# A change to a kernel

A Trainium2 kernel in raw Bass. Each change is traced through the code before it is run; then its result is given, and at the end why.

## The inputs

The reference program's inputs, by name, type and shape:

~~~text
x: float32 [8, 256, 256]
ctx_2048: float32 [8, 64, 256]
mask_Bx1xSxS2_ff0: float32 [8, 1, 256, 64]
mask_BxS2_ik0: int32 [8, 64]
L0_xattn_Wq: float32 [256, 256]
L0_xattn_bq: float32 [256]
L0_xattn_Wk: float32 [256, 64]
L0_xattn_bk: float32 [64]
L0_xattn_Wv: float32 [256, 64]
L0_xattn_bv: float32 [64]
L0_xattn_Wo: float32 [256, 256]
L0_xattn_bo: float32 [256]
L0_xattn_gamma: float32 [256]
L0_xattn_beta: float32 [256]
L1_xattn_q_w: float32 [256, 256]
L1_xattn_q_b: float32 [256]
L1_xattn_kv_w: float32 [256, 512]
L1_xattn_kv_b: float32 [512]
L1_xattn_out_w: float32 [256, 256]
L1_xattn_out_b: float32 [256]
L1_xattn_postnorm_w: float32 [256]
L1_xattn_mlp_w1: float32 [256, 1024]
L1_xattn_mlp_b1: float32 [1024]
L1_xattn_mlp_w2: float32 [1024, 256]
L1_xattn_mlp_b2: float32 [256]
L2_xattn_w_q: float32 [256, 256]
L2_xattn_w_k: float32 [256, 256]
L2_xattn_w_v: float32 [256, 256]
L2_xattn_w_o: float32 [256, 256]
L2_xattn_alpha: float32 []
L3_xattn_ln1_scale: float32 [256]
L3_xattn_ln1_offset: float32 [256]
L3_xattn_wq1: float32 [256, 2048]
L3_xattn_bq1: float32 [2048]
L3_xattn_wk1: float32 [256, 2048]
L3_xattn_bk1: float32 [2048]
L3_xattn_wv1: float32 [256, 2048]
L3_xattn_bv1: float32 [2048]
L3_xattn_wo1: float32 [2048, 256]
L3_xattn_bo1: float32 [256]
L3_xattn_bias_k1: float32 [1, 1, 16, 128]
L3_xattn_bias_v1: float32 [1, 1, 16, 128]
L3_xattn_ln2_scale: float32 [256]
L3_xattn_ln2_offset: float32 [256]
L3_xattn_wq2: float32 [256, 2048]
L3_xattn_bq2: float32 [2048]
L3_xattn_wk2: float32 [256, 2048]
L3_xattn_bk2: float32 [2048]
L3_xattn_wv2: float32 [256, 2048]
L3_xattn_bv2: float32 [2048]
L3_xattn_wo2: float32 [2048, 256]
L3_xattn_bo2: float32 [256]
L3_xattn_bias_k2: float32 [1, 1, 16, 128]
L3_xattn_bias_v2: float32 [1, 1, 16, 128]
L3_xattn_ln_mlp_scale: float32 [256]
L3_xattn_ln_mlp_offset: float32 [256]
L3_xattn_w_fc1: float32 [256, 1024]
L3_xattn_b_fc1: float32 [1024]
L3_xattn_w_fc2: float32 [1024, 256]
L3_xattn_b_fc2: float32 [256]
~~~

## The kernel

This version passes the check below. Parts that the changes do not touch are left out, as marked.

~~~python
from contextlib import ExitStack
import numpy as np
import concourse.bass as bass
from concourse import mybir
F32 = mybir.dt.float32
I32 = mybir.dt.int32
F32R = mybir.dt.float32r
BF16 = mybir.dt.bfloat16
ALU = mybir.AluOpType
ACT = mybir.ActivationFunctionType
X = mybir.AxisListType.X
PARTS = ((0, 0), (0, 1), (1, 0))
# ... lines 13 to 18 left out
P = 128
D = 256
KT = D // P
B = 8
S = 256
SC = 64
QT_B = S // P
NQ = B * QT_B
T = B * S
# ... lines 28 to 33 left out
QUADS, PIECES, UNITS = H1 // 4, 5, 2 * H1
# ... lines 35 to 39 left out
FT = F // P
CH = 512
NCH = T // CH
QC = CH // P
# ... lines 44 to 50 left out
PARTS3 = 2
CONST = dict(ident=(0, P), quarter=(128, 4), parity=(132, 2), half=(134, 2), minus_half=(136, 1))
# ... lines 53 to 67 left out
        self.sem, self.steps, self.per, self.k = sem(name), list(steps), len(steps), 0
# ... lines 69 to 79 left out
class Tally:
    def __init__(self, sem, name, per, owned):
        self.sem, self.per, self.seed = sem(name), per, per + 1
        owned.append(self)
    def at(self, i, k=0):
        return i * self.per + (k + 1 + self.seed)
    def end(self, iterations):
        return self.at(iterations, -1)
class LaterTally(Tally):
    def __init__(self, earlier, iterations, per):
        self.sem, self.per, self.seed = earlier.sem, per, earlier.end(iterations)
# ... lines 91 to 95 left out
def build(nc, io, out):
    ctx = ExitStack()
    with ctx:
# ... lines 99 to 102 left out
        ps = ctx.enter_context(nc.psum_tensor("ps", [P, 8, 512], F32))
# ... lines 104 to 112 left out
        ident = cst[:, 0:P]
# ... lines 114 to 130 left out
        xT = sb("xT", [P, KT, T], where=early)
        nT = sb("nT", [P, KT, T], where=early)
# ... lines 133 to 250 left out
        xc3 = sb("xc3", [P, KT, CH], where=fin)
        hnm = [sb(f"hnm{t}", [P, D], where=fin) for t in range(2)]
        stm = sb("stm", [P, 6], where=fin)
        mvm = [sb(f"mvm{t}", [P, 4], where=fin) for t in range(QC)]
# ... lines 255 to 289 left out
        EM = [mlp_counts(E1, B, up=("scores", FT), down=("heads", QC), turned=("heads_back", QC))]
        AM = [mlp_counts(A1, B, gelu=("weights", FT), h_high=("heads", FT), xc=("heads_turned", QC), wa_high=("q_high", 4))]
        DM = [mlp_counts(D1t, B, h_low=("maxima", FT),
                         stats=("heads", QC), mean=("mean", QC), eps=("normed", QC), normed=("max_low", QC))]
        DM[0].update(tallies("mlp1_dve", own_dve, wa_low=4, x_high=1, wb_high=4))
        DM[0].update(mlp_counts(G1, B, first=("k_ctx_rest", QC), rows=("k_ctx_mid", QC)))
        GM = [mlp_counts(G1, B, x_low=("q_low", 1), wb_low=("k_low", 4), root=("root", QC), xb=("bias", QC))]
        for of, steps in ((EM, dict(up=FT, down=QC, turned=QC)), (AM, dict(gelu=FT, h_high=FT, xc=QC, wa_high=4)),
                          (DM, dict(h_low=FT, wa_low=4, wb_high=4, x_high=1, stats=QC, mean=QC, eps=QC, normed=QC, first=QC, rows=QC)),
                          (GM, dict(x_low=1, wb_low=4, root=QC, xb=QC))):
            turns = lambda k: 1 if k in ("wa_high", "wa_low", "wb_high", "wb_low") else NCH
            of.append({k: LaterTally(of[0][k], turns(k) if k not in ("turned", "xc", "stats", "mean", "eps", "normed", "root") else 0, per)
                       for k, per in steps.items()})
        AM[1]["wb_high"] = Tally(sem, "mlp3_act_wb_high", 4, own_act)
        GM[1]["wa_low"] = Tally(sem, "mlp3_pool_wa_low", 4, own_pool)
        E2 = mlp_counts(E1, B, keys=("q", 1), keys_q=("k", 1), values=("v", 1), values_out=("max_turned", 2), turned=("pieces", 1),
                        scores=("heads_turned", 1), weights_turned=("projected", 1), out=("normed_turned", 1))
        A2 = mlp_counts(A1, B, keys=("q", 1), keys_q=("k", 1), values=("k_high", 1), values_out=("v", 2), turned=("max_high", 1),
# ... lines 308 to 319 left out
        D3t = tallies("attn_dve", own_dve, normed_low=2, stats=2, mean=2, eps=2, normed=2, max=2, floor=2, shifted=2, sum=2, inverse=2, rows=2)
        A3 = tallies("attn_act", own_act, g_high=KT, normed=2, weights=2, copied_a=2, copied_b=2)
        G3 = tallies("attn_pool", own_pool, g_low=KT, root=2, bias=2, weights=2)
        def in_parts(t, a, b, k):
            return t.at(a * (B - PARTS3) + b - PARTS3, k)
        def attn_end(t, a):
            return t.end((a + 1) * B)
        FEED = 8
        def feed(a, i, k):
            s = 2 * i + k - FEED
# ... lines 330 to 336 stand in the diff
            return out
        def settle(eng):
            eng.nop(nofuse=True)
        q_parts = nc.dram_tensor("q_parts", (B, 3 * KT, P, S), BF16, kind="Internal").ap()
        k_parts = nc.dram_tensor("k_parts", (B, 3 * KT, P, KEYS1), BF16, kind="Internal").ap()
        x_rows = io["x"].rearrange("b (t p) d -> p (b t) d", p=P)
        out_rows = out.rearrange("b (t p) d -> p (b t) d", p=P)
        block = ctx.enter_context(nc.Block())
        PER_UNIT, PER_TILE = "TVBCOEM", "SAHPNYXRG"
        def steps0(order, last=None):
# ... lines 347 to 354 left out
        SLOT = ("U U k h K U U V U U Q U q U P U P U N U P U n P U P U B0 U P U B1 b0 U P P U V b1 U P U P P U P U T U t P U P P "
                "U U J h h U P U V j U U W w P U U P r m V M P P h").split()
        assert [SLOT.count(x) for x in "UPVh"] == [UNITS, QUADS * PIECES, QUADS, QUADS]
        OF_BATCH = dict(U=1, P=0, Q=3, K=3, W=1, T=-1, J=-1, N=-2, M=1, q=3, k=3, w=1, t=-1, j=-1, n=-2, m=1, r=-1,
# ... lines 359 to 364 left out
        def slot(n):
            out = []
            order = SLOT_FIRST if n == SLOTS[0] else SLOT
            for at, step in enumerate(order):
                k = order[:at].count(step)
# ... lines 370 to 384 left out
        def start2(k):
            ahead = k - (NQ - 2 * QC)
            return STEPS2 * (k // QC + 1) + (1, 4, 7, 9)[k % QC] if ahead < 0 else STEPS2 * (NCH - 1) + LAST2[ahead]
        def step2(i, h):
            if i == 0:
                return [(move, h // 12) for move in PREP2.get(h, "")]
            at = STEPS2 * i + h
            tiles = range(NQ) if i >= NCH - 1 else reversed(range(NQ))
            return [(move, k) for k in tiles for move in TILE2.get(at - start2(k), "")]
# ... lines 394 to 396 left out
        def _(sp):
# ... lines 398 to 404 left out
            sp.dma_start(xT[:, :, S:T], io["xT"][:, :, S:T]).then_inc(dma_xT, 16)
# ... lines 406 to 410 left out
            def wait(t, i, k=0):
                sp.wait_ge(t.sem, t.at(i, k))
                settle(sp)
# ... lines 414 to 487 left out
            for i in range(NCH):
                for t in range(QC):
                    wait(DM[1]["rows"], i, t)
                    sp.dma_start(out_rows[:, i * QC + t, :], xr[:, i * QC + t, :]).then_inc(dma_out, 16)
            sp.wait_ge(dma_out, 16 * NQ)
        @block.tensor
        def _(pe):
            mm, tr = nc.tensor.matmul, nc.tensor.transpose
# ... lines 496 to 508 left out
            def wait(t, i, k=0):
                pe.wait_ge(t.sem, t.at(i, k))
# ... lines 511 to 544 left out
            def turn0(i, u):
                wait(A0["weights"], i, u)
                wait(A0["high"], i, u - 1)
                for half, name in ((0, "a"), (1, "b")):
                    if half:
                        wait(A0["heads_out"], i, u - 1)
                    for n in range(4):
                        blk = 4 * half + n
                        last = tr(ps[:, 4 + half, n * P:(n + 1) * P], p0[u][:, blk * P:(blk + 1) * P], ident)
# ... lines 554 to 563 left out
            def heads0(i, k):
# ... lines 565 to 567 left out
                for c in range(2):
                    last = tr(ps[:, 6, (2 * (k % 2) + c) * P:(2 * (k % 2) + c + 1) * P], oT0[k % 2][:, c * P:(c + 1) * P], ident)
                last.then_inc(E0["heads"].sem, 1)
            def normed_turned0(i, c):
# ... lines 572 to 576 left out
                for kt in range(KT):
                    last = tr(ps[:, 7, kt * P:(kt + 1) * P], xn0[c][:, kt * P:(kt + 1) * P], ident)
                last.then_inc(E0["normed_turned"].sem, 1)
            def heads_turned0(i, c):
# ... lines 581 to 584 left out
                for kt in range(KT):
                    last = tr(ps[:, 7, kt * P:(kt + 1) * P], ao0[:, kt * P:(kt + 1) * P], ident)
# ... lines 587 to 592 left out
            def project1(i, name, bank):
                for half in range(2):
                    for kt in range(KT):
# ... lines 596 to 598 left out
                        last = mm(ps[:, bank, half * S:(half + 1) * S], lhs, rhs, start=kt == 0, stop=kt == KT - 1)
# ... lines 600 to 615 left out
            for step, i, k in steps0("T1 N-2 S2 V1 H-1 P-1 B0 B1 T2 S3 V2 N-1 T3 H0 V3 P0 T4 Q2 B2 V4 B3"):
# ... lines 617 to 629 left out
                elif step == "T":
# ... lines 631 to 653 left out
                elif step == "N":
# ... lines 655 to 665 left out
            def piece1(i, p):
# ... lines 667 to 672 left out
                bank, q, k = 2 + (QUADS * PIECES * i + p) % 3, qs1[i % 3], ks1[i % 3]
                if r < 4:
                    h = 4 * g + r
                    for c in range(2):
                        last = mm(ps[:, bank, c * S:(c + 1) * S], k[:, h, c * P:(c + 1) * P], q[:, h, :], start=True, stop=True)
                else:
                    for h in range(4 * g, 4 * g + 4):
                        e, c = context_place(h)
                        last = mm(ps[HALF * e:HALF * (e + 1), bank, c * S:(c + 1) * S], k[:, h, S:KEYS1], q[:, h, :],
# ... lines 682 to 696 left out
            def heads_back1(i, t):
                wait(A1["heads"], i, QUADS - 1)
                for g in range(QUADS):
                    last = tr(ps[:, 6 + t, g * P:(g + 1) * P], oT1[:, g, t * P:(t + 1) * P], ident)
                last.then_inc(E1["heads_back"].sem, 1)
            def turn_rows1(step, rows, bank):
                for kt in range(KT):
                    for t in range(QT_B):
                        last = tr(ps[:, bank, (QT_B * kt + t) * P:(QT_B * kt + t + 1) * P], rows[:, t, kt * P:(kt + 1) * P], ident)
                last.then_inc(E1[step].sem, 1)
            def projected1(i):
                wait(A1["heads_turned"], i)
                for t in range(QT_B):
                    for kt in range(KT):
                        last = mm(ps[:, 6, t * D:(t + 1) * D], aoT1[:, kt, t * P:(t + 1) * P], wt(w1, W1, "wo")[:, kt, :],
                                  start=kt == 0, stop=kt == KT - 1)
                last.then_inc(E1["projected"].sem, 1)
            def maxima_turned1(i):
                wait(A1["v"], i)
# ... lines 716 to 727 stand in the diff
                    wait(*((A2["weights_turned"], D2["rows"])[f], (i - 1) * QC - 1))
                wait(AM[m]["gelu"], i, f - 2)
                if f == 0:
                    wait(DM[m]["x_high"], i)
                    wait(GM[m]["x_low"], i)
                if i == 0 and f % 2 == 0:
                    wait(AM[m]["wa_high"], 0, f // 2)
                    wait((GM if m else DM)[m]["wa_low"], 0, f // 2)
                for n, (a, b) in enumerate(PARTS):
# ... lines 737 to 740 left out
            def move2(move, k):
# ... lines 742 to 766 left out
                elif move == "X":
                    wait(DM[0]["rows"], k // QC, k % QC)
                    wait(A2["turned"], k - 1)
                    if k == 0:
                        wait(A2["values_out"], 0, 1)
                    for kt in range(KT):
                        last = tr(ps[:, 6, kt * P:(kt + 1) * P], xr[:, k, kt * P:(kt + 1) * P], ident)
                    last.then_inc(E2["turned"].sem, 1)
                elif move == "S":
                    wait(A2["turned"], k)
# ... lines 777 to 781 left out
                elif move == "T":
                    wait(A2["weights"], k)
                    wait(A2["weights_turned"], k - 1)
                    wait(AM[0]["gelu"], min(k // QC + 1, NCH - 1), FT - 1)
                    tr(ps[0:SC, 0, 0:P], p2[k % 2][:, :], ident).then_inc(E2["weights_turned"].sem, 1)
# ... lines 787 to 790 left out
            def mlp_down(m, w, i, first):
                tiles = (first, first + 1)
                for t in tiles:
                    wait(DM[m]["rows"], i, t - QC)
                for f in range(FT):
                    if first == 0:
                        wait(DM[m]["h_low"], i, f)
                    if i == 0 and first == 0 and f % 2 == 0:
                        wait((AM if m else DM)[m]["wb_high"], 0, f // 2)
# ... lines 800 to 809 left out
            def mlp_products(m, w, done=0):
                for i in range(NCH):
                    for f in range(0 if i else done, FT):
                        mlp_up(m, w, i, f)
                        if m and i == 0 and f == 1:
                            pe.wait_ge(D3t["rows"].sem, attn_end(D3t["rows"], 1))
                            pe.wait_ge(A3["copied_b"].sem, attn_end(A3["copied_b"], 1))
                        if m and i + 1 < NCH and FT - QC <= f:
                            mlp_turn(i + 1, f - (FT - QC))
                    for t in range(0, QC, 2):
                        mlp_down(m, w, i, t)
            for n in SLOTS:
                for move, i, k in slot(n):
# ... lines 823 to 843 left out
                    elif move == "N":
# ... lines 845 to 862 left out
                    elif move == "T":
# ... lines 864 to 877 left out
                    elif move[:2] == "0N":
# ... lines 879 to 883 left out
                    if n == B and move == "T":
# ... lines 885 to 888 left out
                    elif n == B + 1 and move == "N":
                        mlp_up(0, m1, 0, 3)
            pe.wait_ge(A1["normed_turned"].sem, A1["normed_turned"].end(B))
            pe.wait_ge(D1t["normed"].sem, D1t["normed"].end(B))
# ... lines 893 to 897 left out
            def head_own(m, name, bank):
# ... lines 899 to 901 left out
                for n, (a, b) in enumerate(PARTS):
                    for kt in range(KT):
                        last = mm(ps[:, bank, :], head_weights(m, a)["w" + name[0]][:, kt, :], cp3[b][:, kt, :],
# ... lines 905 to 928 left out
            def first_normed(a, k):
                wait(D3t["normed"], a * B, k)
                for kt in range(KT):
                    last = tr(ps[:, 2 * k, kt * P:(kt + 1) * P], hn[k][:, kt * P:(kt + 1) * P], ident)
                last.then_inc(E3["normed"].sem, 1)
# ... lines 934 to 962 left out
                        head_scores(m)
            def attend(a):
                def wait(t, i, k):
                    pe.wait_ge(t.sem, t.at(i, k + a * B * t.per))
                def turn_normed(i, k, first=False):
                    wait(D3t["normed"], i, k)
                    wait(A3["normed"], i, k - 1)
                    if i + (k - 1) // 2 >= PARTS3:
                        pe.wait_ge(D3t["normed_low"].sem, in_parts(D3t["normed_low"], a, i + (k - 1) // 2, (k - 1) % 2))
# ... lines 972 to 981 stand in the diff
                def scores(i, k):
                    t, b = k % 2, i + k // 2
                    wait(A3["normed"], i, k)
                    wait(D3t["shifted"], i, k - 2)
                    if b >= PARTS3:
                        pe.wait_ge(D3t["normed_low"].sem, in_parts(D3t["normed_low"], a, b, t))
                        pe.wait_ge(G3["g_low"].sem, in_parts(G3["g_low"], a, b, KT - 1))
                        for c in range(2):
                            for n, (p, q) in enumerate(PARTS):
                                for kt in range(KT):
                                    last = mm(ps[:, 2 * t + c, :], hs3[:, t, p, kt, :], gs3[:, kt, b if q else b - PARTS3, c * 512:(c + 1) * 512],
                                              start=n == 0 and kt == 0, stop=n == len(PARTS) - 1 and kt == KT - 1)
                    for c in range(0 if b >= PARTS3 else 2):
# ... lines 995 to 998 left out
                def turn(i, k):
# ... lines 1000 to 1002 left out
                    for half, name in ((0, "a"), (1, "b")):
                        wait(A3[f"copied_{name}"], i, k - 1)
                        for n in range(4):
                            blk = 4 * half + n
                            last = tr(ps[:, 4 + half, n * P:(n + 1) * P], p[:, blk * P:(blk + 1) * P], ident)
                        last.then_inc(E3[f"turned_{name}"].sem, 1)
                def rows_out(i, k, half):
                    o = ps[:, 7, 0:D]
                    wait(A3["copied_" + "ab"[half]], i, k)
                    if half == 0:
                        wait(D3t["rows"], i, k - 1)
# ... lines 1014 to 1017 left out
                        last.then_inc(E3["out"].sem, 1)
                def batch(i, left=NQ):
                    for k in range(2):
                        if k + 2 < left:
                            scores(i, k + 2)
                        turn(i, k)
                        if k + 3 < left:
                            turn_normed(i, k + 3)
                        rows_out(i, k, 0)
# ... lines 1027 to 1036 stand in the diff
                pe.wait_ge(DH["small"].sem, DH["small"].end(a + 1))
                scores(0, 1)
                for i in range(B - 2):
                    batch(i)
                batch(B - 2, left=4)
                batch(B - 1, left=2)
            for a in range(2):
                if a:
                    pe.wait_ge(D3t["rows"].sem, attn_end(D3t["rows"], 0))
                    pe.wait_ge(A3["copied_b"].sem, attn_end(A3["copied_b"], 0))
# ... lines 1047 to 1049 left out
            pe.wait_ge(D3t["shifted"].sem, attn_end(D3t["shifted"], 1))
            mlp_products(1, m3)
        @block.scalar
        def _(act):
            def copy(o, x, bias=0.0, scale=1.0):
                return nc.scalar.activation(o, x, ACT.Identity, bias=bias, scale=scale)
# ... lines 1056 to 1059 left out
            def wait(t, i, k=0):
                act.wait_ge(t.sem, t.at(i, k))
            act.dma_start(mask0[:, :, :], io["mask0"].rearrange("b o (t p) k -> p (b o t) k", p=P)).then_inc(dma_m, 16)
            act.wait_ge(dma_k, 32)
            copy(ri0[:, 0:1], const("parity"))
            def keys_ctx1():
                act.wait_ge(dma_xT, 16)
                wait(E1["k_ctx"], 0)
                for mt in range(KT):
                    last = copy(tc1[:, mt, :], ps[:, 4 + mt, :], bias=pvec("L1_bk", mt))
                last.then_inc(A1["k_ctx"].sem, 1)
            def keys_ctx_high1():
                wait(A1["k_ctx"], 0)
                copy(pc1[:, 0, :, :], tc1[:, :, :]).then_inc(A1["k_ctx_high"].sem, 1)
            def keys_rest0():
                act.wait_ge(pdv.sem, pdv.now(0, "k0"))
                for j in range(4):
                    last = copy(kbd[:, 1, 1:B, j * SC:(j + 1) * SC], ps[:, 5, SC:].rearrange("p (b k) -> p b k", k=SC),
                                bk0[:, 1, j:j + 1], const("quarter", j))
                last.then_inc(act_k0_rest, 1)
            def queries0(i):
                wait(E0["q"], i)
                wait(E0["scores"], i, -1)
                for mt in range(KT):
                    last = copy(qp0[0][:, mt, :], ps[:, 7, mt * S:(mt + 1) * S], bias=pvec("L0_bq", mt))
                last.then_inc(A0["q_high"].sem, 1)
            def own1(i, kind, bank):
# ... lines 1087 to 1089 left out
                for mt in range(KT):
                    last = copy(t1[kind][:, mt, :], ps[:, bank, mt * S:(mt + 1) * S], bias=pvec(f"L1_b{kind}", mt))
# ... lines 1092 to 1095 left out
                copy(pt1[kind][i % 2][:, 0, :, :], t1[kind][:, :, :]).then_inc(A1[f"{kind}_high"].sem, 1)
# ... lines 1097 to 1099 left out
            def turned0(i, u):
                wait(E0["values"], i, u - 2)
                for half, name in ((0, "a"), (1, "b")):
                    wait(E0[f"turned_{name}"], i, u)
                    last = copy(pT0[u % 2][:, 4 * half:4 * half + 4, :], ps[:, 4 + half, :].rearrange("p (k n) -> p k n", k=4))
                last.then_inc(A0["high"].sem, 1)
            def heads_out0(i, u):
                wait(E0["values"], i, u)
                wait(E0["heads"], i, u - 2)
                copy(oT0[u % 2][:, :], ps[:, 5, 0:2 * P]).then_inc(A0["heads_out"].sem, 1)
            def normed0(i, c):
# ... lines 1111 to 1113 left out
                copy(xn0[c][:, :], y0[c][:, :], mv0[c][:, 1:2], mv0[c][:, 3:4]).then_inc(A0["normalised"].sem, 1)
            def normed_columns0(i, c):
                wait(E0["normed_turned"], i, c)
                for kt in range(KT):
                    last = copy(xT[:, kt, bass.ds(i * S + c * P, P)], ps[:, 7, kt * P:(kt + 1) * P],
                                pvec("L0_beta", kt), pvec("L0_gamma", kt))
                last.then_inc(A0["normed_turned"].sem, 1)
            def heads_columns0(i, c):
                wait(E0["heads_turned"], i, c)
                wait(E0["projected"], i, c - 1)
                for kt in range(KT):
                    last = copy(aoT0[:, kt, :], ps[:, 7, kt * P:(kt + 1) * P], bias=pvec("L0_bv", kt))
                last.then_inc(A0["heads_turned"].sem, 1)
            for step, i, k in steps0("Q1 O0 R-2 C1 N-2 H-1 O1 E2 C2 R-1 E3 O2 N-1 C3 H0 E4 O3 E5 C4"):
# ... lines 1128 to 1144 left out
                elif step == "N":
# ... lines 1146 to 1157 left out
            def heads1(i, g):
# ... lines 1159 to 1161 left out
                copy(oT1[:, g, :], ps[:, 5, 0:S]).then_inc(A1["heads"].sem, 1)
            def columns1(step, i, bank, o, **scaled):
                wait(E1[step], i)
                for kt in range(KT):
                    last = copy(o(kt), ps[:, bank, kt * S:(kt + 1) * S], **{name: pvec(v, kt) for name, v in scaled.items()})
                last.then_inc(A1[step].sem, 1)
            def values1(i):
# ... lines 1169 to 1173 left out
                copy(vt1[i % 2][:, 0:2, :, 0:D1], ps[:, 7, :].rearrange("p (t h d) -> p t h d", t=QT_B, h=H1)
                     ).then_inc(A1["v"].sem, 1)
            def values_ctx1(half):
                act.wait_ge(ppe.sem, ppe.now(0, ("v1a", "v1b")[half]))
                bank = (4, 2)[half]
                for e in range(2):
                    o = vc1[:, half * B // 2:(half + 1) * B // 2, :, 0:D1].rearrange("p b (g e r) d -> p (b g) e r d", e=2, r=2)[:, :, e]
                    last = copy(o, ps[:, bank:bank + 2, :].rearrange("p k (g e r d) -> p (k g) e r d", e=2, r=2, d=D1)[:, :, e],
                                scale=const("half", e))
                last.then_inc(act_v1, 1)
            def maxima_high1(i):
                wait(E1["max_turned"], i)
# ... lines 1186 to 1196 stand in the diff
                if move in "kv":
                    step = "keys" if move == "k" else "values"
                    wait(E2[step], 0)
                    for mt in range(KT):
                        last = copy(t2[:, mt, :], ps[:, 6 + mt, :])
                    last.then_inc(A2[step].sem, 1)
                elif move == "q":
                    wait(E2["keys_q"], 0)
                    for mt in range(KT):
                        last = copy(k2[:, mt, :, :], ps[:, 6 + mt, :].rearrange("p (b k) -> p b k", b=B))
                    last.then_inc(A2["keys_q"].sem, 1)
                elif move == "w":
                    wait(E2["values_out"], 0, k)
                    copy(v2[:, 4 * k:4 * k + 4, :].rearrange("p b n -> p (b n)"), ps[0:SC, 6:8, :].rearrange("p k n -> p (k n)"),
                         scale=alpha[0:SC, :]).then_inc(A2["values_out"].sem, 1)
                elif move == "x":
                    wait(E2["turned"], k)
                    wait(E2["scores"], k - 2)
                    copy(x2T[k % 2][:, :, :], ps[:, 6, 0:D].rearrange("p (k n) -> p k n", k=KT)
                         ).then_inc(A2["turned"].sem, 1)
# ... lines 1217 to 1222 left out
                elif move == "c":
                    wait(E2["weights_turned"], k)
                    wait(E2["out"], k - 2)
                    copy(pT2[k % 2][:, :], ps[0:SC, 0, 0:P]).then_inc(A2["weights_turned"].sem, 1)
            def mlp_weights(m, w, n):
                cols = slice(n * F // 4, (n + 1) * F // 4)
                copy(w["wa"][0][:, :, cols], w["raw_a"][:, :, cols]).then_inc(AM[m]["wa_high"].sem, 1)
            def mlp_down_high(n):
                f = slice(2 * n, 2 * n + 2)
                copy(m3["wb"][:, f, 0, :], m3["raw_b"][:, f, :]).then_inc(AM[1]["wb_high"].sem, 1)
            def mlp_hidden(m, w, i, f, func):
                wait(EM[m]["up"], i, f)
                wait(DM[m]["h_low"], i, f - 2)
                nc.scalar.activation(w["hf"][f % 2][:, :], ps[:, f % 2, :], func, bias=fvec(m, f)
                                     ).then_inc(AM[m]["gelu"].sem, 1)
                wait(EM[m]["down"], i, -1)
                wait(AM[m]["gelu"], i, f)
                copy(w["h"][0][:, f, :], w["hf"][f % 2][:, :]).then_inc(AM[m]["h_high"].sem, 1)
            def mlp_gelu(m, w, func, done=0):
                for i in range(NCH):
                    for f in range(0 if i else done, FT):
                        mlp_hidden(m, w, i, f, func)
                        if m and i + 1 < NCH and FT - QC <= f:
                            mlp_columns(i + 1, f - (FT - QC))
# ... lines 1247 to 1253 left out
            def rounded(m, part):
# ... lines 1255 to 1259 left out
                copy(wh3[m % 2][:, cols], bun[m % BUNS][:, cols]).then_inc(AH["rounded"].sem, 1)
            def own_high(m, name, bank, column, o):
                wait(EH[name], m)
                wait(DH["differences"], m)
                copy(o[:, :], ps[:, bank, :], bias=db3[m % 2][:, column:column + 1]).then_inc(AH["own_high"].sem, 1)
            def head_scores(m):
                h = m % H3
                wait(EH["scores"], m)
                for mt in range(KT):
                    last = copy(g3[:, mt, :, h * SC:(h + 1) * SC], ps[:, 4 + mt, :].rearrange("p (b k) -> p b k", b=B))
                last.then_inc(AH["scores"].sem, 1)
            def head_out(m):
                h, t = m % H3, m % 2
                wait(EH["out"], m)
                copy(v3[HALF * t:HALF * (t + 1), 0:B:2, h // 2, :], ps[0:HALF, 6:8, :].rearrange("p k (c n) -> p (k c) n", c=2)
                     ).then_inc(AH["out"].sem, 1)
            def context_high(a):
                copy(cp3[0][:, :, :], cT[:, :, :]).then_inc(AH["ctx_high"].sem, 1)
            for n in SLOTS:
                for move, i, k in slot(n):
# ... lines 1280 to 1307 left out
                    elif move[:2] == "0N":
# ... lines 1309 to 1321 left out
            act.wait_ge(D1t["normed"].sem, D1t["normed"].end(B))
# ... lines 1323 to 1332 left out
            def first_normed(a, k):
                wait(E3["normed"], a * B, k)
                copy(hT[k][:, :, :], ps[:, 2 * k, 0:D].rearrange("p (k n) -> p k n", k=KT)).then_inc(A3["normed"].sem, 1)
# ... lines 1336 to 1356 left out
            def attend(a):
                def wait(t, i, k):
                    act.wait_ge(t.sem, t.at(i, k + a * B * t.per))
                def normed(i, k):
                    wait(E3["normed"], i, k)
                    wait(E3["scores"], i, k - 2)
                    o = hs3[:, k % 2, 0, :, :] if i + k // 2 >= PARTS3 else hT[k % 2][:, :, :]
                    copy(o, ps[:, 6, 0:D].rearrange("p (k n) -> p k n", k=KT)).then_inc(A3["normed"].sem, 1)
                def weights(i, k):
                    wait(D3t["shifted"], i, k)
                    exp(p3[k % 2][:, :, :], p3[k % 2][:, :, :], scale=SCALE3).then_inc(A3["weights"].sem, 1)
                def g_high(b, kt):
                    wait(E3["scores"], b - PARTS3, 1)
                    copy(gs3[:, kt, b - PARTS3, :], g3[:, kt, b, :]).then_inc(A3["g_high"].sem, 1)
                def copied(i, k):
                    wait(E3["out"], i, k - 1)
                    for half, name in ((0, "a"), (1, "b")):
                        wait(E3[f"turned_{name}"], i, k)
                        copy(pT3[half][:, :, :], ps[:, 4 + half, :].rearrange("p (k n) -> p k n", k=4)
                             ).then_inc(A3[f"copied_{name}"].sem, 1)
                def batch(i, left=NQ, first=False):
                    for k in range(2):
                        copied(i, k)
                        if first and k == 0:
# ... lines 1381 to 1389 stand in the diff
                            g_high(i + k + PARTS3, 1 - k)
# ... lines 1391 to 1397 stand in the diff
                                act.wait_ge(dma_m3, 32)
                                act.wait_ge(E3["scores"].sem, E3["scores"].at(B + 3, 1))
                                mlp_weights(1, m3, n)
                            elif move == "C":
                                mlp_down_high(n)
                normed(0, 2)
                weights(0, 0)
                g_high(PARTS3, 0)
                batch(0, first=True)
                for i in range(1, B - 2):
                    batch(i)
                batch(B - 2, left=4)
                batch(B - 1, left=2)
# ... lines 1411 to 1419 left out
        def _(dve):
# ... lines 1421 to 1457 left out
            def wait(t, i, k=0):
                dve.wait_ge(t.sem, t.at(i, k))
            def own(t, i, k, ins):
                ins.then_inc(t.sem, 1)
                dve.wait_ge(t.sem, t.at(i, k))
# ... lines 1463 to 1477 left out
            def maxima0(i, u):
                wait(D0t["masked"], i, u)
                v.tensor_reduce(mx0[u][:, :], p0[u][:, :].rearrange("p (h k) -> p h k", k=SC), X, ALU.max
# ... lines 1481 to 1493 left out
                                ).then_inc(D0t["normed"].sem, 1)
# ... lines 1495 to 1512 left out
            for step, i, k in steps0("N-2 Q1 H-1 A2 M4 Y-1 H0 N-1 M5 A3 M6 Y0 M7"):
# ... lines 1514 to 1533 left out
                elif step == "N":
                    normed0(i, k)
            def maxima1(i, u):
# ... lines 1537 to 1540 left out
                v.tensor_reduce(nm1[i % 2][:, t, h:h + 1], ps[:, u % 2, 0:KEYS1], X, ALU.max, negate=True
# ... lines 1542 to 1565 left out
                last.then_inc(D1t["normed"].sem, 1)
# ... lines 1567 to 1569 left out
            def mlp_stats(i, t):
                rows, mv = xr[:, i * QC + t, :], mvm[t]
# ... lines 1572 to 1576 left out
            def mlp_normed(i, t):
                mv = mvm[t]
                wait(GM[1]["root"], i, t)
                wait(EM[1]["turned"], i, t - 2)
                v.tensor_scalar(hnm[t % 2][:, :], xr[:, i * QC + t, :], mv[:, 0:1], mv[:, 3:4], ALU.subtract, ALU.mult
                                ).then_inc(DM[1]["normed"].sem, 1)
            def mlp_input_high(m, w, i):
                if m:
                    wait(AM[1]["xc"], i, QC - 1)
                wait(EM[m]["up"], i - 1, -1)
                x = xc3[:, :, :] if m else nT[:, :, i * CH:(i + 1) * CH]
                v.tensor_copy(w["x"][i % 2][0][:, :, :], x).then_inc(DM[m]["x_high"].sem, 1)
            def move2(move, k):
                sm = sm2[k % 2]
                if move == "m":
# ... lines 1592 to 1594 left out
                    own(D2["maxima"], k, 0, v.tensor_reduce(sm[:, 3:4], ps[:, 7, 0:SC], X, ALU.max, negate=True))
                    v.tensor_scalar(sm[:, 0:1], sm[:, 3:4], SCALE2, None, ALU.mult).then_inc(D2["shift"].sem, 1)
                elif move == "s":
                    wait(A2["weights"], k)
                    own(D2["sum"], k, 0, v.tensor_reduce(sm[:, 1:2], p2[k % 2][:, :], X, ALU.add))
# ... lines 1600 to 1604 left out
            def mlp_up_low(m, w, n):
                cols = slice(n * F // 4, (n + 1) * F // 4)
                wait(AM[m]["wa_high"], 0, n)
# ... lines 1608 to 1612 left out
            def mlp_hidden_low(m, w, i, f):
                wait(AM[m]["h_high"], i, f)
                v.tensor_tensor(w["h"][1][:, f, :], w["hf"][f % 2][:, :], w["h"][0][:, f, :].bitcast(F32), ALU.subtract
                                ).then_inc(DM[m]["h_low"].sem, 1)
            def mlp_rows(m, w, done=0):
                for i in range(NCH):
                    for f in range(0 if i else done, FT):
                        mlp_hidden_low(m, w, i, f)
                        if m and i + 1 < NCH and 2 <= f < 2 + QC:
                            mlp_normed(i + 1, f - 2)
                        if m and i == 0 and f < QC:
# ... lines 1624 to 1626 left out
                    for t in range(QC):
# ... lines 1628 to 1636 left out
                        rows = xr[:, i * QC + t, :]
# ... lines 1638 to 1643 left out
            def own_low(m, name, k, bank, parts):
                wait(AH["own_high"], m, k)
                v.scalar_tensor_tensor(parts[1][:, :], ps[:, bank, :], db3[m % 2][:, k:k + 1], parts[0][:, :].bitcast(F32),
# ... lines 1647 to 1745 left out
            def attend(a):
                def wait(t, i, k):
                    dve.wait_ge(t.sem, t.at(i, k + a * B * t.per))
                def own3(name, i, k, ins):
                    ins.then_inc(D3t[name].sem, 1)
                    wait(D3t[name], i, k)
                def rows(i, k):
                    return xr[:, bass.ds(2 * i + k, 1), :].rearrange("p o n -> p (o n)")
                def stats(i, k):
# ... lines 1755 to 1759 left out
                    v.tensor_scalar(mv[:, 2:3], mv[:, 1:2], EPS3, None, ALU.add).then_inc(D3t["eps"].sem, 1)
                def normed(i, k):
# ... lines 1762 to 1764 left out
                    v.tensor_scalar(hn[k % 2][:, 1:D], rows(i, k)[:, 1:D], mv[:, 0:1], mv[:, 3:4], ALU.subtract, ALU.mult
                                    ).then_inc(D3t["normed"].sem, 1)
                def shifted(i, k):
# ... lines 1768 to 1770 left out
                    own3("max", i, k, v.tensor_reduce(mx3[t][:, :, 0], sc, X, ALU.max, negate=True))
                    wait(G3["weights"], i, k - 2)
                    own3("floor", i, k, v.tensor_reduce(p3[t][:, :, SC], mx3[t][:, :, :], X, ALU.min))
                    v.tensor_tensor(p3[t][:, :, 0:SC], sc, p3[t][:, :, SC:SC + 1].broadcast_to([P, H3, SC]), ALU.add
                                    ).then_inc(D3t["shifted"].sem, 1)
                def inverse(i, k):
                    t = k % 2
                    wait(A3["weights"], i, k)
                    wait(G3["weights"], i, k - 2)
                    own3("sum", i, k, v.tensor_reduce(sm3[t][:, :], p3[t][:, :, :], X, ALU.add))
                    v.reciprocal(sm3[t][:, :], sm3[t][:, :]).then_inc(D3t["inverse"].sem, 1)
                def normed_low(i, k):
                    t = k % 2
                    wait(A3["normed"], i, k)
                    v.tensor_tensor(hs3[:, t, 1, :, :], ps[:, 6, 0:D].rearrange("p (k n) -> p k n", k=KT),
                                    hs3[:, t, 0, :, :].bitcast(F32), ALU.subtract).then_inc(D3t["normed_low"].sem, 1)
                def residual(i, k):
                    wait(E3["out"], i, k)
                    wait(G3["bias"], i, k)
                    v.tensor_tensor(rows(i, k), ps[:, 7, 0:D], rows(i, k), ALU.add).then_inc(D3t["rows"].sem, 1)
                def batch(i, left=NQ):
                    for k in range(2):
                        if k + 4 < left:
# ... lines 1794 to 1806 stand in the diff
                        if a == 0 and (i, k) == (B - 3, 1):
                            dve.wait_ge(dma_ln, 32)
                            head_columns(H3)
                        for move, t in feed(a, i, k):
                            if move == "N":
                                mlp_stats(0, t)
                def early(left):
                    if left == -7:
                        stats(0, 0)
                    elif left == -6:
# ... lines 1817 to 1819 left out
                    elif left == -5:
                        stats(0, 1)
                    elif left == -4:
# ... lines 1823 to 1834 left out
                for i in range(B - 2):
                    batch(i)
                batch(B - 2, left=4)
                batch(B - 1, left=2)
            for a in range(2):
                if a == 1:
                    dve.wait_ge(E3["out"].sem, attn_end(E3["out"], 0))
                    dve.wait_ge(G3["bias"].sem, attn_end(G3["bias"], 0))
                    dve.wait_ge(A3["copied_b"].sem, attn_end(A3["copied_b"], 0))
# ... lines 1844 to 1847 left out
        def _(pool):
# ... lines 1849 to 1855 left out
            pool.wait_ge(G1["rows"].sem, G1["rows"].at(0, 1))
# ... lines 1857 to 1863 left out
            def wait(t, i, k=0):
                pool.wait_ge(t.sem, t.at(i, k))
# ... lines 1866 to 1922 left out
            for step, i, k in steps0("R-2 G-4 K1 M2 X0 G-3 M3 R-1 M4 M5 X1", "M2 R-2 G-4 M3 X0 G-3 R-1 M4 M5 X1"):
# ... lines 1924 to 1939 left out
                elif step == "X":
# ... lines 1941 to 1980 left out
            def mlp_root(i, t):
                wait(DM[1]["eps"], i, t)
                root(mvm[t][:, 3:4], mvm[t][:, 2:3]).then_inc(GM[1]["root"].sem, 1)
            def mlp_input_low(m, w, i):
                wait(DM[m]["x_high"], i)
                high, low = w["x"][i % 2]
                x = xc3[:, :, :] if m else nT[:, :, i * CH:(i + 1) * CH]
                g.tensor_tensor(low[:, :, :], x, high[:, :, :].bitcast(F32), ALU.subtract).then_inc(GM[m]["x_low"].sem, 1)
            def mlp_up_low(n):
                cols = slice(n * F // 4, (n + 1) * F // 4)
                wait(AM[1]["wa_high"], 0, n)
                g.tensor_tensor(m3["wa"][1][:, :, cols], m3["raw_a"][:, :, cols], m3["wa"][0][:, :, cols].bitcast(F32), ALU.subtract
                                ).then_inc(GM[1]["wa_low"].sem, 1)
            def mlp_down_low(m, w, n):
                f = slice(2 * n, 2 * n + 2)
                wait((AM if m else DM)[m]["wb_high"], 0, n)
# ... lines 1997 to 2003 left out
            def mlp_low(m, w, bias):
                for i in range(NCH):
                    for t in range(QC):
                        if t == 2:
                            if m and i + 1 < NCH:
                                for k in range(QC):
                                    mlp_root(i + 1, k)
# ... lines 2011 to 2016 left out
                        g.tensor_tensor(w["xb"][t % 2][:, :], xr[:, i * QC + t, :], prow(bias), ALU.add).then_inc(GM[m]["xb"].sem, 1)
# ... lines 2018 to 2034 left out
            pool.wait_ge(D1t["normed"].sem, D1t["normed"].end(B))
# ... lines 2036 to 2043 left out
            def attend(a):
                def wait(t, i, k):
                    pool.wait_ge(t.sem, t.at(i, k + a * B * t.per))
                def root3(i, k):
                    wait(D3t["eps"], i, k)
                    root(mv3[k % 2][:, 3:4], mv3[k % 2][:, 2:3]).then_inc(G3["root"].sem, 1)
                def weights(i, k):
                    t = k % 2
                    wait(D3t["inverse"], i, k)
                    wait(E3["turned_b"], i, k - 2)
                    g.tensor_tensor(pn3[t][:, :, :], p3[t][:, :, 0:SC], sm3[t][:, :].unsqueeze(2).broadcast_to([P, H3, SC]), ALU.mult
                                    ).then_inc(G3["weights"].sem, 1)
                def bias(i, k):
                    wait(D3t["normed"], i, k)
                    settle(pool)
                    g.tensor_tensor(xq(i, k), xq(i, k), vs3[:, :], ALU.add).then_inc(G3["bias"].sem, 1)
                def g_low(b, kt):
                    pool.wait_ge(A3["g_high"].sem, in_parts(A3["g_high"], a, b, kt))
                    g.tensor_tensor(gs3[:, kt, b, :], g3[:, kt, b, :], gs3[:, kt, b - PARTS3, :].bitcast(F32), ALU.subtract
                                    ).then_inc(G3["g_low"].sem, 1)
# ... lines 2064 to 2081 stand in the diff
                            elif move == "c":
                                mlp_down_low(1, m3, t)
                first, end = a * H3, (a + 1) * H3
                if a:
                    low(first + 1, 0)
                for m in range(first, end):
                    if m + 1 < end:
                        low(m + 1, 1)
                    if m == 0:
                        first_columns()
                    if m + 2 < end:
                        low(m + 2, 0)
                    if m + 7 == end:
                        root3(0, 0)
                    elif m + 5 == end:
                        root3(0, 1)
                for t in (DH["out"], EH["out"], AH["out"], AH["scores"]):
                    pool.wait_ge(t.sem, t.end(end))
                pool.wait_ge(DH["small"].sem, DH["small"].end(a + 1))
# ... lines 2101 to 2109 stand in the diff
                if a:
                    pool.wait_ge(E3["out"].sem, attn_end(E3["out"], 0))
                    pool.wait_ge(D3t["rows"].sem, attn_end(D3t["rows"], 0))
                attend(a)
            pool.wait_ge(E3["out"].sem, attn_end(E3["out"], 1))
            pool.wait_ge(D3t["rows"].sem, attn_end(D3t["rows"], 1))
            mlp_low(1, m3, "b_fc2")
def kernel(**inputs):
    import concourse.bacc as bacc
# ... lines 2119 to 2122 left out
    def column(v):
        return v.reshape(-1, P).T
# ... lines 2125 to 2129 left out
        np.eye(P, dtype=f), (rows[:, None] // D0 % 4 == np.arange(4)).astype(f) * f(SCALE0),
# ... lines 2131 to 2143 left out
    def heads(n):
        g = lambda name: a[f"L3_xattn_{name}{n}"]
        out = np.zeros((H3, P, BUN), f)
        for h in range(H3):
# ... lines 2148 to 2150 left out
            out[h, :, WQ + 1:WQ + 1 + D] = last_first(g("wq")[:, c].T)
# ... lines 2152 to 2156 left out
    arrays = {
        "x": a["x"], "xT": tiles(a["x"].reshape(T, D).T).reshape(P, KT, T),
        "ctxT": tiles(a["ctx_2048"].reshape(C, D).T).reshape(P, KT, C),
# ... lines 2160 to 2166 left out
        "w2": np.concatenate([tiles(a["L2_xattn_w_q"]), tiles(a["L2_xattn_w_k"].T), tiles(a["L2_xattn_w_v"].T),
                              tiles(a["L2_xattn_w_o"].T)], 1),
# ... lines 2169 to 2181 left out
~~~

## The check

Each version is built for the chip and then run in the instruction-level simulator with its race detector on. The run must end, and the outputs must be finite and agree with the reference within bounds. A version can fail by a data race, a semaphore race, a deadlock, NaN or inf, wrong values, a read of memory that it has not written, or a refusal by the build. The simulator fills memory that was never written with NaN and refuses most reads of bytes that still belong to an earlier tile.

## Change 1, to the kernel above

~~~diff
--- before.py
+++ after.py
@@ -330,7 +330,8 @@
             if not a or s < 0:
                 return []
             out = [("N", s), ("A", s)] if s < QC else []
-            out += [("T", s - 1), ("a", s - 1)] if 1 <= s <= QC else []
+            out += [("T", s - 1)] if 1 <= s <= QC else []
+            out += [("a", s - 3)] if 3 <= s <= QC + 2 else []
             out += [("X", 0)] if s == QC else []
             out += [("x", 0)] if s == QC + 1 else []
             out += [("C", s - QC), ("c", s - QC)] if QC <= s < QC + 4 else []
@@ -716,12 +717,12 @@
                 wait(D1t["maxima"], i, UNITS - 1)
                 tr(ps[0:QT_B * H1, 7, 0:P], nm1[i % 2][:, :, :].rearrange("p t h -> p (t h)"), ident
                    ).then_inc(E1["max_turned"].sem, 1)
-            def mlp_turn(i, t, bank=None):
+            def mlp_turn(i, t, spare=False):
                 wait(DM[1]["normed"], i, t)
-                wait(AM[1]["xc"], i, t - (2 if bank is None else 1))
-                bank = 6 + t % 2 if bank is None else bank
+                wait(AM[1]["xc"], i, t - (1 if spare else 2))
+                to = ps[:, 6, D:2 * D] if spare else ps[:, 6 + t % 2, 0:D]
                 for kt in range(KT):
-                    last = tr(ps[:, bank, kt * P:(kt + 1) * P], hnm[t % 2][:, kt * P:(kt + 1) * P], ident)
+                    last = tr(to[:, kt * P:(kt + 1) * P], hnm[t % 2][:, kt * P:(kt + 1) * P], ident)
                 last.then_inc(EM[1]["turned"].sem, 1)
             def mlp_up(m, w, i, f):
                 if m == 0 and i >= 2 and f < 2:
@@ -972,10 +973,6 @@
                     if first:
                         for t in (DH["out"], AH["out"]):
                             pe.wait_ge(t.sem, t.end((a + 1) * H3))
-                    else:
-                        for move, tile in feed(a, i, k - 4) if k >= 4 else feed(a, i - 1, k - 2):
-                            if move == "T":
-                                pe.wait_ge(AM[1]["xc"].sem, AM[1]["xc"].at(0, tile))
                     for kt in range(KT):
                         last = tr(ps[:, 6, kt * P:(kt + 1) * P], hn[k % 2][:, kt * P:(kt + 1) * P], ident)
                     last.then_inc(E3["normed"].sem, 1)
@@ -1027,10 +1024,7 @@
                         rows_out(i, k, 1)
                         for move, tile in feed(a, i, k):
                             if move == "T":
-                                if k + 3 < left:
-                                    wait(A3["normed"], i, k + 3)
-                                    pe.wait_ge(D3t["normed_low"].sem, in_parts(D3t["normed_low"], a, i + (k + 3) // 2, (k + 3) % 2))
-                                mlp_turn(0, tile, bank=6)
+                                mlp_turn(0, tile, spare=True)
                 pe.wait_ge(D2["rows"].sem, D2["rows"].end(NQ))
                 scores(0, 0)
                 turn_normed(0, 2, first=True)
@@ -1186,11 +1180,12 @@
                 if i:
                     act.wait_ge(dma_max, 64 * i)
                 copy(mp1[:, 0, :], ps[0:QT_B * H1, 7, 0:P]).then_inc(A1["max_high"].sem, 1)
-            def mlp_columns(i, t, bank=None):
+            def mlp_columns(i, t, spare=False):
                 wait(EM[1]["turned"], i, t)
                 wait(GM[1]["x_low"], i - 1)
+                turned = ps[:, 6, D:2 * D] if spare else ps[:, 6 + t % 2, 0:D]
                 for kt in range(KT):
-                    last = copy(xc3[:, kt, t * P:(t + 1) * P], ps[:, 6 + t % 2 if bank is None else bank, kt * P:(kt + 1) * P],
+                    last = copy(xc3[:, kt, t * P:(t + 1) * P], turned[:, kt * P:(kt + 1) * P],
                                 pvec("lnm_o", kt), pvec("lnm_s", kt))
                 last.then_inc(AM[1]["xc"].sem, 1)
             def move2(move, k):
@@ -1381,9 +1376,6 @@
                             weights(0, 1)
                         if k + 3 < left:
                             normed(i, k + 3)
-                        for move, t in feed(a, i, k):
-                            if move == "T":
-                                mlp_columns(0, t, bank=6)
                         if k + 2 < left:
                             weights(i, k + 2)
                         if i + k + PARTS3 < B:
@@ -1391,7 +1383,9 @@
                         if a == 0 and i == B - 2:
                             rounded(H3, k)
                         for move, n in feed(a, i, k):
-                            if move == "X":
+                            if move == "T":
+                                mlp_columns(0, n, spare=True)
+                            elif move == "X":
                                 act.wait_ge(AM[1]["xc"].sem, AM[1]["xc"].at(0, QC - 1))
                                 copy(m3["x"][0][0][:, :, :], xc3[:, :, :]).then_inc(DM[1]["x_high"].sem, 1)
                             elif move == "A":
@@ -1794,13 +1788,13 @@
                             stats(i, k + 4)
                         if k + 2 < left:
                             shifted(i, k + 2)
+                        if k + 3 < left and i + (k + 3) // 2 >= PARTS3:
+                            normed_low(i, k + 3)
                         for move, t in feed(a, i, k):
                             if move == "T":
                                 mlp_normed(0, t)
                         if k + 4 < left:
                             normed(i, k + 4)
-                        if k + 3 < left and i + (k + 3) // 2 >= PARTS3:
-                            normed_low(i, k + 3)
                         if k + 2 < left:
                             inverse(i, k + 2)
                         residual(i, k)
@@ -2064,18 +2058,19 @@
                 def batch(i, left=NQ):
                     for k in range(2):
                         bias(i, k)
-                        if k + 4 < left:
-                            root3(i, k + 4)
                         if k + 2 < left:
                             weights(i, k + 2)
+                        for move, t in feed(a, i, k):
+                            if move == "N":
+                                mlp_root(0, t)
+                        if k + 5 < left:
+                            root3(i, k + 5)
                         if i + k + PARTS3 < B:
                             g_low(i + k + PARTS3, 1 - k)
                         if a == 0 and (i, k) in ((B - 2, 1), (B - 1, 0)):
                             low(H3, 1 - k)
                         for move, t in feed(a, i, k):
-                            if move == "N":
-                                mlp_root(0, t)
-                            elif move == "a":
+                            if move == "a":
                                 mlp_up_low(t)
                             elif move == "x":
                                 mlp_input_low(1, m3, 0)
@@ -2101,9 +2096,11 @@
                 for k in range(2):
                     root3(0, k + 2)
                     weights(0, k)
+                root3(0, 4)
                 g_low(PARTS3, 0)
-                for i in range(B - 2):
+                for i in range(B - 3):
                     batch(i)
+                batch(B - 3, left=6)
                 batch(B - 2, left=4)
                 batch(B - 1, left=2)
             for a in range(2):
~~~

### Trace

1. The diff, hunk by hunk.
- `feed`: move "a" (`mlp_up_low`) shifts from s=1..4 to s=3..6; "T" stays at s=1..4.
- PE `mlp_turn`: the fed turns write `ps[:, 6, D:2 * D]` instead of bank 6 columns 0:256; the wait on `AM[1]["xc"]` is unchanged.
- PE `turn_normed`: the wait on `AM[1]["xc"]` before writing bank 6 is removed.
- PE `batch`: the waits on `A3["normed"]` and `D3t["normed_low"]` before `mlp_turn` are removed.
- ACT `mlp_columns`: reads `ps[:, 6, D:2 * D]` when spare.
- ACT `batch` (two hunks): `mlp_columns` moves from just after `normed(i, k + 3)` to the end of the step.
- DVE `batch`: `normed_low(i, k + 3)` moves ahead of `mlp_normed`.
- Pool `batch`: `root3` runs for k+5, after `weights` and `mlp_root`.
- Pool prologue: adds `root3(0, 4)` and `batch(B - 3, left=6)`.

2. Numbers. QC=4, B=8, D=256, s = 2i+k-8, and feeding happens only for a=1. "T" falls at (4,1) tile 0, (5,0) tile 1, (5,1) tile 2, (6,0) tile 3. Columns 256:512 lie within the 512 fp32 columns of bank 6. PE writes them in `mlp_turn` before ACT reads them, since `mlp_columns` begins with `wait(EM[1]["turned"], i, t)`. Both operands are legal for their engines.

3. Does `root3` still run 16 times per pass? Write n=2i+k. Tiles 0 and 1 are rooted early, tiles 2 and 3 in the prologue loop, and tile 4 by the new line. Batches 0..4 (left=16) give n+5 = 5..14. `batch(5, left=6)` gives 15 at k=0 and nothing at k=1. Batches 6 and 7 give none. The total is 16, in order, matching per=2 over 8 batches. `weights` still runs in batch 5 because k+2<6.

4. Can the earlier `root3` deadlock?
- Pool step n waits on `D3t["eps"]` of tile n+5, produced by `stats(i, k + 4)` at the head of DVE step n+1.
- DVE step n ends with `residual`, which needs `G3["bias"]` of n, the first move of pool step n, and with `mlp_stats`.
- DVE `normed(n+4)` needs the root from pool step n-1, which needs `stats` at the head of DVE step n, issued before it.
- `g_low(b, 1)` now sits behind `root3` at pool (b-2,0). PE needs it in `scores` at batch b-1, after the `out` that the DVE residual needs.
- `root3(0, 4)` needs the first `stats` of DVE batch 0; the DVE prologue is left out.
No printed wait closes a cycle.

5. Is `mv3` overwritten early? `root3(n+5)` writes column 3 of the slot that `normed(n+3)` read in DVE step n-1. It waits on `eps` of n+5, issued in DVE step n+1. The Trainium skill, page "PSUM — Partial Sum Buffer", gives the VectorE queue as strict FIFO, and that wait separates the two. `mlp_root(0, t)` waits on `DM[1]["eps"]`, set at the end of the same DVE step, and pool's `bias` comes before it.

6. Move "a". Steps s=3..6 exist, the largest s being 7, so n=0..3 all run. Each waits on `AM[1]["wa_high"]`, issued by ACT at s=0..3. The consumer `mlp_up` waits on `wa_low`. The allocation of `raw_a` is left out.

7. Is `mlp_turn` still ordered after the readers of `ps[:, 6, 0:D]`, now that two waits are gone? At (4,1) PE runs `turn_normed(4, 4)`, then `mlp_turn(0, 0)` with `wait(DM[1]["normed"], i, t)`. On DVE the new order is `normed_low(4, 4)`, which waits on `A3["normed"]` of (4,4), then `mlp_normed(0, 0)`. ACT's read is therefore complete through the semaphore chain, and DVE's read precedes the incrementing instruction on the same queue. At (6,0), left=4 and k+3=3<4, so `normed_low(6, 3)` is still in front. The DVE move replaces both removed waits.

8. Does moving `normed_low` up block DVE? It needs `turn_normed(n+3)`, which waits on `D3t["normed"]` of n+3 from DVE step n-1. Its write to `hs3[:, t, 1]` is covered because ACT `normed` waits on `E3["scores"]` of k-2. `mlp_turn` of tile t waits on `xc` of t-1, from the end of the previous ACT step, whose own wait is met by the previous `mlp_turn`. Nothing hangs here.

9. Is the next `turn_normed` ordered after `mlp_columns`? ACT at (4,1) issues `copied(4,1)`, `normed(4,4)`, `weights(4,3)`, `g_high(7,0)`, and then `mlp_columns(0, 0)`, which reads bank 6 columns 256:512 on all 128 partitions. PE at (5,0) then passes these waits:
- `scores(5,2)`: `A3["normed"]` of tile 12 (value 10+18+1+3=32, from `normed(4,4)`), `shifted` of tile 10, `normed_low` of tile 12, and `g_low(6,1)`, which follows `g_high(6,1)` of ACT step (4,0).
- `turn(5,0)`: `copied_a` and `copied_b` of (4,1); three lines of it are left out.
- `turn_normed(5,3)`: `D3t["normed"]` of tile 13 from DVE step (4,1), `A3["normed"]` at 32 again, and `normed_low` of tile 12.
Every ACT instruction reached by these printed waits comes before `mlp_columns(0, 0)`. The removed block waited on `xc` at tile 0 at exactly this point: `feed(a, 4, 1)` yields ("T", 0). PE's transposes into `ps[:, 6, 0:256]` are now unordered against ACT's read of `ps[:, 6, 256:512]`.

10. Do disjoint columns make this safe? The Trainium skill, page "PSUM — Partial Sum Buffer", states that two engines on one bank and quadrant collide even at different addresses, and that guarding must be by bank × quadrant, not by address. Both accesses cover all four quadrants of bank 6. The same gap recurs at `turn_normed(5,4)` against tile 1 and at `turn_normed(6,3)` against tile 2. After tile 3 no `turn_normed` follows, since k+3=4 is not below left=4.

11. The rest of bank 6. DVE `normed_low(5,3)` waits on ACT `normed(5,3)`, which is queued after `mlp_columns(0, 0)`, so those two readers are kept apart. At s=4, "T" precedes "X" in the list, and "X" waits on `xc` of tile 3. The later `mlp_turn(1, 0)` follows `mlp_up`, which waits on `x_high`, itself behind that wait. The non-spare slices cover the same columns as before.

12. Weighing. Counts, operands and wait cycles hold in steps 2 to 8. The one fault found is the unordered PE write and ACT read of PSUM bank 6, first met at pass a=1, step (5,0). The bytes are disjoint, so values would not change in simulation. Twelve score matmuls lie between the two accesses on PE, so an overlap in time is possible rather than certain, while the missing order holds on every schedule. The forecast is a data race reported as a bank conflict; a pass is the alternative if the detector goes by bytes or by actual overlap.

Verdict before the run: it fails with a data race (chance of passing: 24 in 100).

### Result

The version failed with a data race.

~~~text
PsumBankConflict: PSUM bank conflict (core 0): PE WRITE(ps) and the earlier Activation READ(ps) both use PSUM bank 6, partitions 0-31, and nothing orders them: the earlier instruction is Activation instruction #1010 and engine PE is only synchronized with Activation instructions through #1005.
Prior Instruction I-10668 : ACT Activation out=[dt.float32@xc3_set+512:[[1024, 128], [1, 128]]] in=[dt.float32@ps_set+3456:[[4096, 128], [1, 128]], dt.float32@vec_set+21:[[38, 128], [1, 1]], dt.float32@vec_set+19:[[38, 128], [1, 1]], 0] func=ActivationFunctionType.Identity  update:S[l1_act_heads_turned]++1
Current Instruction I-7267 :  PE Matmult wait:S[attn_dve_normed_low]>=24 out=[dt.float32@ps_set+3072:[[4096, 128], [1, 128]]] in=[dt.float32@cst_set:[[137, 128], [1, 128]], dt.float32@hn1_set:[[256, 128], [1, 128]]] start_tensor_calc=True stop_tensor_calc=True is_transpose=True tile_size=(128, 128) tile_position=(0, 0) 
~~~

## Trying a fix

Step 9 found it. ACT #1010 reads `ps_set+3456` in `mlp_columns(0, 0)`; the PE write at `ps_set+3072`, waiting `attn_dve_normed_low` >= 24, is `turn_normed(5, 3)`. PE knows ACT only through #1005. Repair: restore the deleted `xc` wait, which also covers tiles 1 and 2.

~~~diff
--- before.py
+++ after.py
@@ -974,4 +974,8 @@
                         for t in (DH["out"], AH["out"]):
                             pe.wait_ge(t.sem, t.end((a + 1) * H3))
+                    else:
+                        for move, tile in feed(a, i, k - 4) if k >= 4 else feed(a, i - 1, k - 2):
+                            if move == "T":
+                                pe.wait_ge(AM[1]["xc"].sem, AM[1]["xc"].at(0, tile))
                     for kt in range(KT):
                         last = tr(ps[:, 6, kt * P:(kt + 1) * P], hn[k % 2][:, kt * P:(kt + 1) * P], ident)
~~~

The wait puts each fed `mlp_columns` before the next `turn_normed`. A cycle is the new risk, since the copy now ends its ACT step; but the moves before it need only scores, turns and maxima of that same step, so none closes. The three fed tiles followed by a turn are all covered. What remains is a second fault behind the first, likely in the later `a` moves, whose buffers are allocated in left-out lines. Chance of passing: 80 in 100.

The patched version passed the check.

The run confirms that the restored wait, added alone, passes with the rest of the change kept; no chip ran it. It cures the fault: the next `turn_normed`, and the PE instructions behind it, now wait for the fed copy. The forecast's "need only scores, turns and maxima of that same step" is false: `copied` waits for `E3["out"]` of the step before, `g_high(7, 1)` for scores issued there, and `mlp_weights` for `dma_m3` and for scores of an earlier batch. Its doubt about the `a` moves was a guess at left-out lines.

## Why change 1 failed

The deciding rule stands in the message and in the Trainium skill, page "PSUM — Partial Sum Buffer": two engines on one bank × quadrant must be ordered, even on disjoint columns. Before the change the `else:` block in `turn_normed` supplied that order. By the same page a chip is harmed when the two accesses overlap in time: `PSUM_COLLISION`, status 1004, and mostly wrong reads. How often they overlap is not run.

The trace in hindsight. Steps 9 and 10 decided it: they named `turn_normed(5,3)` against `mlp_columns(0, 0)` and applied the bank rule. The values 32, 16 roots and twelve matmuls recount correctly.

Step 9's ACT list omits `mlp_weights`: at s=1 the move ("A", 1) precedes ("T", 0). Step 9 rested on left-out lines of `turn`; the message shows that they order PE after nothing beyond #1005.

Steps 4 to 6 rested on left-out DVE lines and allocations. The patched version keeps those pool and `feed` changes and passed, so the check found no deadlock, overwrite or early read in them. Steps 7 and 8 hold in that run too: the two waits that the DVE move replaces stay removed, and nothing hangs. Step 12's doubt is settled: the detector goes by bank and ordering.

To carry over. When a change moves a PSUM result to free columns of a bank that other engines still use and removes waits for that reason, check each removed wait again by bank × quadrant. Look at the next TensorE write to the bank as well as the previous readers.
